# A change to a kernel

A Trainium2 kernel in raw Bass. Each change is traced through the code before it is run; then its result is given, and at the end why.

## The inputs

From the reference program:

~~~python
kernel_name = 'mk_lm_tower_d2_tok_ids768_r4_0a9972'
~~~

The reference program's inputs, by name, type and shape:

~~~text
x: int32 [32, 128]
L0_tok_emb_table: float32 [50257, 192]
L0_tok_ln_gamma: float32 [192]
L0_tok_ln_beta: float32 [192]
L0_attn_w_qkv: float32 [192, 576]
L0_attn_b_qkv: float32 [576]
L0_attn_w_proj: float32 [192, 192]
L0_attn_b_proj: float32 [192]
L0_ffn_Wqk: float32 [192, 384]
L0_ffn_bqk: float32 [384]
L0_ffn_Wv: float32 [3, 192, 64]
L0_ffn_bv: float32 [3, 64]
L0_ffn_conv_w: float32 [64, 1, 3]
L0_ffn_conv_b: float32 [64]
L0_ffn_glob: float32 [4, 64]
L0_ffn_pos_bias: float32 [64, 64]
L0_ffn_Wg1: float32 [192, 32]
L0_ffn_bg1: float32 [32]
L0_ffn_Wg2: float32 [32, 3]
L0_ffn_bg2: float32 [3]
L0_ffn_Wp: float32 [192, 192]
L0_ffn_bp: float32 [192]
L1_attn_ln_w: float32 [192]
L1_attn_w_comp: float32 [192, 128]
L1_attn_w_qkv: float32 [128, 576]
L1_attn_w_reso: float32 [128, 48]
L1_attn_qn_w: float32 [16]
L1_attn_kn_w: float32 [16]
L1_attn_w_outgate: float32 [128, 192]
L1_attn_head_decay: float32 [12]
L1_attn_temperature: float32 [1]
L1_attn_w_proj: float32 [192, 192]
L1_attn_memn_w: float32 [192]
L1_attn_ffn_ln_w: float32 [192]
L1_attn_w1: float32 [192, 512]
L1_attn_w2: float32 [192, 512]
L1_attn_w3: float32 [512, 192]
L1_ffn_ln1_g: float32 [192]
L1_ffn_ln1_b: float32 [192]
L1_ffn_in_proj_w: float32 [576, 192]
L1_ffn_in_proj_b: float32 [576]
L1_ffn_out_proj_w: float32 [192, 192]
L1_ffn_out_proj_b: float32 [192]
L1_ffn_ln2_g: float32 [192]
L1_ffn_ln2_b: float32 [192]
L1_ffn_router_w: float32 [8, 192]
L1_ffn_router_b: float32 [8]
L1_ffn_w1: float32 [8, 192, 768]
L1_ffn_b1: float32 [8, 768]
L1_ffn_w2: float32 [8, 768, 192]
L1_ffn_b2: float32 [8, 192]
~~~

## The kernel

This version passes the check below. Parts that the changes do not touch are left out, as marked.

~~~python
from contextlib import ExitStack
import concourse.bass as bass
import numpy as np
from concourse import mybir
F32 = mybir.dt.float32
BF16 = mybir.dt.bfloat16
I32 = mybir.dt.int32
U32 = mybir.dt.uint32
ALU = mybir.AluOpType
ACT = mybir.ActivationFunctionType
X = mybir.AxisListType.X
RMAX = bass.bass_isa.ReduceOp.max
RADD = bass.bass_isa.ReduceOp.add
P = 128
T = 32
D = 192
C = 96
H = 12
DH = 16
G = 4
# ... lines 21 to 24 left out
E, FF = 8, 768
# ... lines 26 to 30 left out
def per(g, n, k):
    return g * n + k
class Chain:
    def __init__(self, eng, sem):
        self.eng, self.sem, self.k = eng, sem, 0
    def step(self, ins):
        self.k += 1
        ins.then_inc(self.sem, 1)
        self.eng.wait_ge(self.sem, self.k)
# ... lines 40 to 45 left out
        return np.eye(P, dtype=np.float32)
# ... lines 47 to 74 left out
def tower(nc, a, out):
    with ExitStack() as ctx:
        def sb(name, shape, dt=F32):
            return ctx.enter_context(nc.sbuf_tensor(name, shape, dt))
        def sem(name):
            return ctx.enter_context(nc.semaphore(name))
        bank = [ctx.enter_context(nc.psum_tensor(f"bank{i}", [P, 512], F32)) for i in range(8)]
# ... lines 82 to 99 left out
        WK = sb("WK", [P, 9984])
        used = [0]
        def work(n, dt=F32, fresh=False):
# ... lines 103 to 105 left out
            at = used[0]
# ... lines 107 to 154 left out
        SX, RX, SW, RW, SP_, RP, SQ, RQ, SK, RK, SV, RV, XW, XWQ, XWK, SS, RSS, SA, AV, SO, RO, OW = range(22)
# ... lines 156 to 260 left out
        def vector_attn(v, ch):
# ... lines 262 to 367 left out
            def out_of(t):
                v.wait_ge(c_op, t + 1)
                ps = bank[4 + t % 2][:, 0:D]
# ... lines 371 to 412 left out
        def pool_attn(pool):
            def with_bias(g, b):
                r2 = tiles(resid[:, g * (G * D) + 2 * b * D:g * (G * D) + 2 * (b + 1) * D])
                nc.gpsimd.tensor_tensor(r2, r2, bprojb[:, :].unsqueeze(1).to_broadcast([P, 2, D]), ALU.add).then_inc(b_resid, 1)
# ... lines 417 to 426 left out
        def tensor_attn(pe):
# ... lines 428 to 444 left out
            def features(o, b, g):
                for c in range(2):
                    mm = nc.tensor.matmul(bank[b][:, :], wq[0:C, c, o * P:(o + 1) * P], tokens(xqT_all, g)[0:C, c, :],
                                          start=(c == 0), stop=(c == 1))
                return mm
# ... lines 450 to 484 left out
            for g in range(NG):
                qk = tokens(qk_all, g)
# ... lines 487 to 508 left out
            def scores(t):
                n, i = t // G, t % G
                qk = tokens(qk_all, n)
# ... lines 512 to 522 left out
            def times_v(t):
                pe.wait_ge(c_p, 4 * t + 4)
                if t >= 2:
                    pe.wait_ge(c_o, t - 1)
                ps = bank[4 + t % 2]
                vq = vq_all[:, t * D:(t + 1) * D]
                nc.tensor.matmul(ps[:, 0:D], ones_m128[:, :], vq, start=True, stop=False, skip_group_check=True)
                for j in range(4):
                    for k in range(3):
                        head = 4 * k + j
                        mm = nc.tensor.matmul(ps[:, head * DH:(head + 1) * DH], pq[:, (4 * t + j) % 16, k * P:(k + 1) * P],
                                              vq[:, head * DH:(head + 1) * DH], start=False,
                                              stop=(j == 3 and k == 2), skip_group_check=True)
                mm.then_inc(c_op, 1)
# ... lines 537 to 564 left out
        def scalar_attn(act):
# ... lines 566 to 571 left out
            for g in range(NG):
                for o in range(6):
# ... lines 574 to 577 left out
                    nc.scalar.activation(tq[:, o, :], bank[1 + r % 5][:, :], ACT.Identity, bias=bqk[:, o:o + 1],
                                         scale=col(XW)).then_inc(a_qk, 1)
# ... lines 580 to 626 left out
        W = Region(R2)
# ... lines 628 to 638 left out
        W = Region(R3)
        mw_qk_flat = W.take(2 * 6 * P)
        mw_qk, mw_v, mw_o = chunks2(mw_qk_flat), chunks2(W.take(2 * D)), chunks2(W.take(2 * D))
        m_rank = W.take(G * E)
        mb_qk = W.take(6)
        m_ln1g, m_ln1b, m_ln2g, m_ln2b, mw_r = W.take(2), W.take(2), W.take(2), W.take(2), chunks2(W.take(2 * E))
# ... lines 645 to 648 left out
        Q = Region(sb("routing", [P, T + 2 * E + 2 + P]))
        r_tok, r_base, r_run, r_dump, r_ones = Q.take(T), Q.take(E), Q.take(E), Q.take(2), Q.take(P)
# ... lines 651 to 709 left out
        for o in range(6):
            for j in range(4):
                at = D * (o // 3) + DH * (4 * (o % 3) + j)
# ... lines 713 to 726 left out
        M = 2
# ... lines 728 to 734 left out
        def in_turns(eng, first, second, over=lambda: None):
# ... lines 736 to 739 left out
        def in_turns_apart(eng, first, second, over=lambda: None, at_start=lambda: (), at_end=lambda: ()):
# ... lines 741 to 767 left out
        streams = [Own(), Own()]
# ... lines 769 to 785 left out
        def tiles_of(g, a):
            return tiles(resid[:, bass.ds((g * 2 + a.n) * (M * D), M * D)])
        def turn(a, src, b, ready):
            for c in range(2):
                for i in range(M):
                    mm = nc.tensor.transpose(a.bank[b][0:C, c * NM + i * P:c * NM + (i + 1) * P],
                                             src[:, i, c * C:(c + 1) * C], ident[:, :])
            mm.then_inc(ready, 1)
        def take_turned(a, b, dst, ready, scale=None, bias=None):
            if scale is None:
                nc.scalar.activation(dst[0:C], chunks2(a.bank[b][0:C, :]), ACT.Copy).then_inc(ready, 1)
                return
            for c in range(2):
                kw = {} if bias is None else {"bias": bias[0:C, c:c + 1]}
                ins = nc.scalar.activation(dst[0:C, c, :], a.bank[b][0:C, c * NM:(c + 1) * NM], ACT.Identity,
                                           scale=scale[0:C, c:c + 1], **kw)
            ins.then_inc(ready, 1)
# ... lines 803 to 825 left out
        def two(a, b):
            return tiles(a.bank[b][:, 0:M * D])
        def variances(v, ch, a, f, src):
            for i in range(M):
                ins = nc.vector.bn_stats(a.st[:, i, :], src[:, i, :])
            ch.step(ins)
            for i in range(M):
                ins = nc.vector.bn_aggr(a.mv[:, i, :], a.st[:, i, :])
            ch.step(ins)
            nc.vector.tensor_scalar(a.ve[:, 0:M], a.mv[:, :, 1], 1e-5, None, ALU.add).then_inc(f.var, 1)
        def normalised(v, a, f, src, dst, at):
            v.wait_ge(f.root, at)
# ... lines 838 to 845 left out
        def mean_squares(v, a, f, at):
            v.wait_ge(f.squared, at)
            nc.vector.tensor_scalar(a.ve[:, 0:M], a.mv[:, :, 0], 1.0 / D, 1e-6, ALU.mult, ALU.add).then_inc(f.var, 1)
        def roots(pool, a, f, at, n=M):
            pool.wait_ge(f.var, at)
            nc.gpsimd.tensor_tensor(a.rs[:, 0:n], a.ve[:, 0:n], mhalf[:, 0:n], ALU.pow).then_inc(f.root, 1)
# ... lines 852 to 855 left out
        pe_cleared, act_cleared, pool_cleared = [sem(n + "_cleared") for n in ("pe", "act", "pool")]
        def clear_share(eng, n, k):
            for s in [s for a in streams for s in a.sems[0:n]][k::4]:
# ... lines 859 to 909 left out
        def vector_f_1(v, ch, g, a, f):
            variances(v, ch, a, f, tiles_of(g, a))
            yield
            normalised(v, a, f, tiles_of(g, a), a.x, per(g, 1, 1)).then_inc(f.x, 1)
            yield
            v.wait_ge(f.qk, per(g, 3, 1))
# ... lines 916 to 922 left out
            v.wait_ge(f.v_p, per(g, 1, 1))
            nc.vector.tensor_tensor(a.vv, a.bank[2][:, 0:M * VG].rearrange("p (t n) -> p t n", t=M),
                                    fb_vg.unsqueeze(1).to_broadcast([P, M, VG]), ALU.add).then_inc(f.v, 1)
# ... lines 926 to 934 left out
            nc.vector.tensor_tensor(a.gt, a.gt, over_e(a.m4), ALU.subtract).then_inc(f.gate_in, 1)
        def vector_f_2(v, ch, g, a, f):
# ... lines 937 to 939 left out
            nc.vector.tensor_tensor(a.gt, a.ge, over_e(a.m4), ALU.mult).then_inc(f.gate_in, 1)
# ... lines 941 to 950 left out
            for i in range(M):
# ... lines 952 to 958 left out
                nc.vector.tensor_reduce(a.nm[:, i, :], a.s[:, i], X, ALU.max, negate=True).then_inc(f.rowmax, 1)
# ... lines 960 to 964 left out
            for i in range(M):
                v.wait_ge(f.exp, per(g, M, i + 1))
# ... lines 967 to 983 left out
        def tensor_f_1(pe, g, a, f):
            pe.wait_ge(f.x, per(g, 1, 1))
            turn(a, a.x, 0, f.xTp)
            pe.wait_ge(f.xT, per(g, 1, 1))
# ... lines 988 to 994 left out
            mm.then_inc(f.v_p, 1)
# ... lines 996 to 1003 left out
            pe.wait_ge(f.qk, per(g, 3, 3))
# ... lines 1005 to 1039 left out
        def scalar_f_1(act, g, a, f):
# ... lines 1041 to 1044 left out
            nc.scalar.activation(a.qkT[:, 0, :], a.bank[3][:, 0:NM], ACT.Identity, bias=fb_qk[:, 0:1]).then_inc(f.qk, 1)
            yield
            act.wait_ge(f.gate_in, per(g, 2, 1))
            nc.scalar.activation(a.ge, a.gt, ACT.Exp).then_inc(f.gate_exp, 1)
            act.wait_ge(f.qk_p, per(g, 3, 2))
            for o in range(2):
                ins = nc.scalar.activation(a.qkT[:, 2 + o, 0:P], a.bank[1][:, o * P:(o + 1) * P], ACT.Identity,
                                           bias=fb_qk[:, 2 + o:3 + o])
            ins.then_inc(f.qk, 1)
            act.wait_ge(f.qk_p, per(g, 3, 3))
            nc.scalar.activation(a.qkT[:, 1, :], a.bank[0][:, 0:NM], ACT.Identity, bias=fb_qk[:, 1:2]).then_inc(f.qk, 1)
        def scalar_f_2(act, g, a, f):
            act.wait_ge(f.gate_in, per(g, 2, 2))
            nc.scalar.activation(a.ge, a.gt, ACT.Exp).then_inc(f.gate_exp, 1)
            for i in range(M):
# ... lines 1060 to 1063 left out
                ins.then_inc(f.exp, 1)
# ... lines 1065 to 1141 left out
        l_s0, l_s1 = sem("l_s0"), sem("l_s1")
# ... lines 1143 to 1149 left out
        def heads(x):
            return x.rearrange("p (h d) -> p h d", d=DH)
# ... lines 1152 to 1228 left out
        def norm_stats(v, ch, g, a, f, eps):
# ... lines 1230 to 1236 left out
            nc.vector.scalar_tensor_tensor(out=a.ve[:, M:2 * M], in0=a.ve[:, 0:M], scalar=eps, in1=a.mv[:, :, 1],
                                           op0=ALU.mult, op1=ALU.add).then_inc(f.var, 1)
# ... lines 1239 to 1247 left out
        def vector_l_1(v, ch, g, a, f):
# ... lines 1249 to 1252 left out
            for i in range(M):
                v.wait_ge(f.cat, per(g, M, i + 1))
                ve = a.ve[:, 24 * i:24 * i + 24]
# ... lines 1256 to 1282 left out
            for i in range(M):
                v.wait_ge(f.features_exp, per(g, M, i + 1))
                w = slice(384 * i, 384 * i + 384)
                nc.vector.scalar_tensor_tensor(out=a.pad[:, i, :, 0:DH], in0=heads(a.a[:, w]), scalar=0.0,
                                               in1=heads(a.qk[:, w]), op0=ALU.max, op1=ALU.add).then_inc(f.pads, 1)
# ... lines 1288 to 1300 left out
            nc.vector.tensor_tensor(a.va[:, :, :, 0:DH], a.r.rearrange("p t (h d) -> p t h d", d=DH),
                                    a.z.unsqueeze(3).to_broadcast([P, M, H, DH]), ALU.mult).then_inc(f.value, 1)
# ... lines 1303 to 1308 left out
        def vector_l_2(v, ch, g, a, f):
            for i in range(M):
                v.wait_ge(f.out_p, per(g, M, i + 1))
                ps = a.bank[2 + i][:, 0:384].rearrange("p (h n) -> p h n", n=32)
# ... lines 1313 to 1325 left out
            nc.vector.tensor_tensor(a.x, a.x, a.xr, ALU.add).then_inc(f.x, 1)
# ... lines 1327 to 1333 left out
            ins.then_inc(f.ffn_in, 1)
# ... lines 1335 to 1359 left out
        def times_v(pe, g, a, f, i):
            pe.wait_ge(f.value, per(g, 1, 1))
            pe.wait_ge(f.decayed, per(g, 4 * M, 4 * M))
            for k in range(3):
                for j in range(4):
                    mm = nc.tensor.matmul(a.bank[i][32 * j:32 * j + 32, k * P:(k + 1) * P], a.va[:, i, 4 * k + j, :],
                                          a.p[:, 4 * i + j, k * P:(k + 1) * P], start=True, stop=True)
            mm.then_inc(f.oT_p, 1)
        def turned_back(pe, g, a, f, i):
            pe.wait_ge(f.oT, per(g, M, i + 1))
            for k in range(3):
                mm = nc.tensor.transpose(a.bank[2 + i][:, k * P:(k + 1) * P], a.ts[:, i, k, :], ident[:, :])
            mm.then_inc(f.out_p, 1)
# ... lines 1373 to 1382 left out
        def tensor_l_1(pe, g, a, f):
            pe.wait_ge(f.xr, per(g, 1, 1))
            turn(a, a.xr, 0, f.xT_p)
            yield
            pe.wait_ge(f.xT, per(g, 3, 1))
# ... lines 1388 to 1414 left out
        def tensor_l_2(pe, g, a, f):
            pe.wait_ge(f.xT, per(g, 3, 2))
            token_product(a, lw_proj, 1, f.proj_p)
            yield
            pe.wait_ge(f.ffn_in, per(g, 1, 1))
            turn_doubled(a, a.xr, 2, f.xT_p)
            pe.wait_ge(f.xT, per(g, 3, 3))
# ... lines 1422 to 1432 left out
        def scalar_l_rates(act):
            act.wait_ge(s_wf, 16 * len(loads_f + loads_l))
            nc.scalar.activation(l_ld, l_hd, ACT.Exp, scale=-1.0).then_inc(l_s1, 1)
# ... lines 1436 to 1445 left out
        def scalar_l_1(act, g, a, f):
            act.wait_ge(f.xT_p, per(g, 3, 1))
# ... lines 1448 to 1451 left out
            for i in range(M):
# ... lines 1453 to 1455 left out
                nc.scalar.activation(a.qk[:, i * 384:(i + 1) * 384], q[:, 0:384], ACT.Copy).then_inc(f.cat, 1)
# ... lines 1457 to 1465 left out
            nc.scalar.activation(a.z2, a.z, ACT.Sin, scale=float(np.pi / 4)).then_inc(f.gate_s, 1)
            act.wait_ge(f.gate_s, per(g, 1, 1))
            nc.scalar.activation(a.z2, a.z2, ACT.Square).then_inc(f.gate_t, 1)
            for i in range(M):
                act.wait_ge(f.features_in, per(g, M, i + 1))
                w = slice(384 * i, 384 * i + 384)
                nc.scalar.activation(a.qk[:, w], a.b[:, w], ACT.Exp).then_inc(f.features_exp, 1)
# ... lines 1473 to 1479 left out
            nc.scalar.activation(a.z, a.pz, ACT.Tanh, scale=0.125).then_inc(f.gate_t, 1)
            for i in range(M):
                act.wait_ge(f.oT_p, per(g, M, i + 1))
                nc.scalar.activation(a.ts[:, i, 0:3, :], a.bank[i][:, 0:384].rearrange("p (k n) -> p k n", k=3),
                                     ACT.Copy).then_inc(f.oT, 1)
# ... lines 1485 to 1488 left out
            act.wait_ge(f.xT_p, per(g, 3, 2))
            take_turned(a, 0, a.xT, f.xT)
        def scalar_l_2(act, g, a, f):
# ... lines 1492 to 1494 left out
            act.wait_ge(f.xT_p, per(g, 3, 3))
# ... lines 1496 to 1503 left out
        for a in streams:
            a.m_qk = take(6 * NM, 6)
            a.m_va = take(M * H * 32).rearrange("p (t h n) -> p t h n", t=M, h=H)
            a.m_ao, a.m_top = take(M * D, M), take(M * 384, M)
            a.m_e = take(M * 4 * 384).rearrange("p (t j n) -> p t j n", t=M, j=4)
            a.m_den = take(M * H, M)
            a.m_tT = chunks2(take(2 * NM))
            a.m_st, a.m_mv, a.m_ve, a.m_rs, a.m_nb = take(6 * M, M), take(2 * M, M), take(2 * M), take(2 * M), take(M)
        W = Region(R2)
        for a in streams:
            a.r_row = W.take(M * 2 * WID).rearrange("p (t n d) -> p t n d", t=M, n=2)
            a.r_lg, a.r_eg, a.r_left, a.r_is, a.r_sel, a.r_run, a.r_dest = [W.take(M * E).rearrange("p (t e) -> p t e", t=M)
                                                                         for _ in range(7)]
            a.r_one = [W.take(M * E).rearrange("p (t e) -> p t e", t=M) for _ in range(2)]
            a.r_max, a.r_top, a.r_at = W.take(M), [W.take(M) for _ in range(2)], W.take(2 * M).rearrange("p (n t) -> p n t", n=2)
            a.r_ati = W.take(2 * M).bitcast(I32).rearrange("p (n t) -> p n t", n=2)
        assert W.at <= l_at
        R2_used = W.at
        def m_signals(a):
            s = Own()
            s.n_var, s.n_root, s.x, s.late, s.xT_p, s.xT, s.qk_p, s.qk, s.v_p, s.scores, s.rowmax, s.top_p, s.topped, \
# ... lines 1525 to 1555 stand in the diff
                top = a.m_top[:, i, :].rearrange("p (k j s) -> p k j s", k=3, j=4)
# ... lines 1557 to 1666 stand in the diff
                f = m_signals(a)
                pool.wait_ge(f.n_var, per(g, 1, 1))
                nc.gpsimd.tensor_tensor(a.m_rs, a.m_ve, mhalf[:, 0:2 * M], ALU.pow).then_inc(f.n_root, 1)
            def root_of_attended(g, a, sent):
                f = m_signals(a)
                if sent:
                    pool.wait_ge(x_sc[a.n], per(g, 80, 0))
                pool.wait_ge(f.var, per(g, 1, 1))
                nc.gpsimd.tensor_tensor(a.rs[:, 0:M], a.ve[:, 0:M], mhalf[:, 0:M], ALU.pow).then_inc(f.root, 1)
            def send(g, a):
                f = m_signals(a)
                pool.wait_ge(f.r_dst, per(g, 1, 1))
                nc.gpsimd.tensor_tensor(still[:, 2 + a.n:3 + a.n], mhalf[:, 0:1], mhalf[:, 0:1], ALU.add)
                for i in range(M):
                    for n in range(2):
                        pool.indirect_dma_start(out=xs, out_offset=bass.IndirectOffsetOnAxis(
                            ap=a.r_ati[:, n, i:i + 1].bitcast(U32), axis=0), in_=a.r_row[:, i, n, :], in_offset=None
                        ).then_inc(x_sc[a.n], 16)
                pair = g * 2 + a.n
                pool.dma_start(acc[bass.ds(pair * (M * P), M * P), :].rearrange("(t p) d -> p t d", p=P),
                               tiles(resid[:, bass.ds(pair * (M * D), M * D)])).then_inc(x_sc[a.n], 16)
            def phase(S, T_, N_, L_, R):
                if L_:
                    root_of_rows(*L_)
                if T_:
                    root_of_attended(*T_, sent=T_[1].n == 0 and not (isinstance(T_[0], int) and T_[0] == 0))
                if R:
                    send(*R)
                    if R[1].n == 1:
                        pool.wait_ge(x_sc[1], per(R[0], 80, 80))
# ... lines 1697 to 1701 left out
        def tensor_m(pe):
            def scores(g, a, i, done, turned):
# ... lines 1704 to 1709 left out
                mm.then_inc(done, 1)
            def tops_turned(g, a, i):
                f = m_signals(a)
                pe.wait_ge(f.rowmax, per(g, 4 * M, (5, 8)[i]))
                for k in range(3):
                    mm = nc.tensor.transpose(a.bank[i][:, k * P:(k + 1) * P], a.m_top[:, i, k * P:(k + 1) * P], ident[:, :])
                mm.then_inc(f.top_p, 1)
            def times_v(g, a, i):
                f = m_signals(a)
                pe.wait_ge(f.exp, per(g, 4 * M, (5, 8)[i]))
                for k in range(3):
                    for j in range(4):
                        mm = nc.tensor.matmul(a.bank[i][32 * j:32 * j + 32, k * P:(k + 1) * P], a.m_va[:, i, 4 * k + j, :],
                                              a.m_e[:, i, j, k * P:(k + 1) * P], start=True, stop=True)
                mm.then_inc(f.oT_p, 1)
            def turned_back(g, a, i):
                f = m_signals(a)
                pe.wait_ge(f.oT, per(g, M, i + 1))
                for k in range(3):
                    mm = nc.tensor.transpose(a.bank[2 + i][:, k * P:(k + 1) * P], a.m_e[:, i, 0, k * P:(k + 1) * P],
                                             ident[:, :])
                mm.then_inc(f.pv_p, 1)
            def with_bias(x, w, out):
                for i in range(M):
                    n = w.shape[2]
                    nc.tensor.matmul(out[:, i * n:(i + 1) * n], x[0:C + 1, 0, i * P:(i + 1) * P], w[0:C + 1, 0, :],
                                     start=True, stop=False)
                    mm = nc.tensor.matmul(out[:, i * n:(i + 1) * n], x[0:C, 1, i * P:(i + 1) * P], w[0:C, 1, :],
                                          start=False, stop=True)
                return mm
            def features(a, n):
                f = m_signals(a)
                for o in (2 * n, 2 * n + 1):
                    mm = product(a, mw_qk, slice(o * P, (o + 1) * P), a.bank[(0, 1, 1)[n]][:, (o % 2) * NM:(o % 2 + 1) * NM])
                mm.then_inc(f.qk_p, 1)
            def positions(g, a, at):
                f = m_signals(a)
                pe.wait_ge(f.r_sel, per(g, 1, 1))
                nc.tensor.matmul(at, l_tri, a.r_sel.rearrange("p t e -> p (t e)"), start=True, stop=False)
                nc.tensor.matmul(at, r_ones, a.r_run.rearrange("p t e -> p (t e)"), start=False, stop=True).then_inc(f.r_pos_p, 1)
            def phase(S, T_, N_, L_, R):
                if S:
# ... lines 1752 to 1813 stand in the diff
            turn(streams[0], streams[0].hs, 0, f0.xT_p)
            pe.wait_ge(f0.xT, 1)
            features(streams[0], 1)
            features(streams[0], 0)
            pe.wait_ge(f0.qk, 1)
            features(streams[0], 2)
            pe.wait_ge(f0.qk, 2)
            with_bias(streams[0].xT, mw_v, streams[0].bank[0]).then_inc(f0.v_p, 1)
            in_phases(phase, pe)
        def scalar_m(act):
            def take_rows(g, a):
                f = m_signals(a)
                act.wait_ge(f.xT_p, per(g, 1, 1))
                take_turned(a, 0, a.xT, f.xT, scale=m_ln1g, bias=m_ln1b)
            def take_features(g, a, n):
                f = m_signals(a)
                act.wait_ge(f.qk_p, per(g, 3, n + 1))
                for o in ((2, 3), (0, 1), (4, 5))[n]:
                    kw = {"scale": DH ** -0.5} if o < 3 else {}
                    ins = nc.scalar.activation(a.m_qk[:, o, :], a.bank[(1, 0, 1)[n]][:, (o % 2) * NM:(o % 2 + 1) * NM],
                                               ACT.Identity, bias=mb_qk[:, o:o + 1], **kw)
                ins.then_inc(f.qk, 1)
            def take_values(g, a):
                f = m_signals(a)
                act.wait_ge(f.v_p, per(g, 1, 1))
                for i in range(M):
                    ins = nc.scalar.activation(a.m_va[:, i, :, 0:DH], heads(a.bank[0][:, i * D:(i + 1) * D]), ACT.Copy)
                ins.then_inc(f.qk, 1)
            def base(g, a):
                f = m_signals(a)
                for i in range(M):
                    ins = nc.scalar.activation(a.x[:, i, :], tiles_of(g, a)[:, i, :], ACT.Identity,
                                               bias=a.m_nb[:, i:i + 1], scale=a.m_rs[:, i:i + 1])
                ins.then_inc(f.late, 1)
            def exponentials(g, a, i):
                f = m_signals(a)
                act.wait_ge(f.scoresT, per(g, M, i + 1))
                for j in range(4):
                    nc.scalar.activation(a.m_e[:, i, j, :], a.bank[j][:, 0:384], ACT.Exp).then_inc(f.exp, 1)
            def take_out(g, a, i):
                f = m_signals(a)
                act.wait_ge(f.oT_p, per(g, M, i + 1))
                nc.scalar.activation(a.m_e[:, i, 0, :], a.bank[i][:, 0:384], ACT.Copy).then_inc(f.oT, 1)
            def take_attended(g, a):
                f = m_signals(a)
                act.wait_ge(f.T2_p, per(g, 1, 1))
                take_turned(a, 2, a.m_tT, f.T2)
            def rows_to_send(g, a):
                f = m_signals(a)
                act.wait_ge(f.ffn_in, per(g, 1, 1))
                for i in range(M):
                    nc.scalar.activation(a.r_row[:, i, :, 2:WID], a.xr[:, i, :].unsqueeze(1).to_broadcast([P, 2, D]), ACT.Copy)
# ... lines 1866 to 1901 stand in the diff
            take_rows(0, p0)
            for n in range(3):
                take_features(0, p0, n)
            take_values(0, p0)
            base(0, p0)
            in_phases(phase, act)
        NR = 2 * P
        NT = NR // P
        NP = T * P // NR
        NX = (2 * T * P + E * (NR - 1)) // NR
        B3 = 3
        assert NX % B3 == 0
        TURNS = NX // B3
        PAIRS = FC // 2
        XR = E * T * P + NR
        xs = nc.dram_tensor("moe_rows_in", (XR, WID), F32).ap()
        acc = nc.dram_tensor("moe_sum", (T * P + NR, D), F32).ap()
        W = Region(R1)
# ... lines 1920 to 1923 left out
        x_T, x_in = [chunks2(W.take(2 * NR)) for _ in range(B3)], [h.take(NT * (WID + HE)).rearrange("p (t d) -> p t d", t=NT)
# ... lines 1925 to 1927 left out
        W = Region(R3[:, R3_used:])
# ... lines 1929 to 1938 left out
        x_sel_r, x_pos_p, x_read, x_dup, x_turned, x_xT, x_up, x_gelu, x_dn, x_out, x_add, x_end_st, s_zero = [
            sem("x_" + n) for n in ("sel", "pos_p", "read", "dup", "turned", "xT", "up", "gelu", "dn", "out", "add", "end_st",
                                    "zero")]
        x_w, x_x = [[sem(f"x_{n}{b}") for b in range(B3)] for n in ("w", "x")]
        x_sc = [sem(f"x_sc{b}") for b in range(2)]
# ... lines 1944 to 2048 left out
        def tensor_x(pe):
            pe.wait_ge(x_sel_r, 1)
            nc.tensor.matmul(bank[0][:, 400:400 + E], r_ones, r_run, start=True, stop=True).then_inc(x_pos_p, 1)
# ... lines 2052 to 2104 left out
        def scalar_x(act):
            def take_rows(g, h):
                act.wait_ge(x_turned, per(g, B3, h + 1))
                for c in range(2):
                    ins = nc.scalar.activation(x_T[h][:, c, :], bank[6][:, c * NR:(c + 1) * NR], ACT.Identity,
                                               scale=x_ln2g[:, c:c + 1], bias=x_ln2b[:, c:c + 1])
                ins.then_inc(x_xT, 1)
            def group_of(g, h, more):
                for p in range(PAIRS):
                    act.wait_ge(x_up, per(g, B3 * PAIRS, h * PAIRS + p + 1))
                    for n in range(2):
                        q = p + PAIRS * n
                        ins = nc.scalar.activation(x_hid[q], bank[(0, 2, 0)[p] + n][:, 0:NR], ACT.Gelu,
                                                   bias=xb_1[h][:, q:q + 1])
# ... lines 2119 to 2129 left out
        def _(sp):
# ... lines 2131 to 2145 left out
            for o in range(6):
                for j in range(4):
                    at = D * (o // 3) + DH * (4 * (o % 3) + j)
# ... lines 2149 to 2153 left out
        def _(v):
# ... lines 2155 to 2183 left out
        def _(pool):
# ... lines 2185 to 2214 left out
        def _(pe):
            tensor_attn(pe)
        @block.scalar
        def _(act):
            for g in range(NG):
                act.wait_ge(n2_shift, g + 1)
                for i in range(G):
                    ins = nc.scalar.activation(rows_of(R3, g)[:, i, :], rows_of(resid, g)[:, i, :], ACT.Identity,
                                               bias=shift2[:, g % 2, i:i + 1], scale=rs2[:, 2 + g % 2, i:i + 1])
# ... lines 2224 to 2246 left out
    return run(nc, [arrays], core_ids=[0]).results[0]["out_0"]
~~~

## The check

Each version is built for the chip and then run in the instruction-level simulator with its race detector on. The run must end, and the outputs must be finite and agree with the reference within bounds. A version can fail by a data race, a semaphore race, a deadlock, NaN or inf, wrong values, a read of memory that it has not written, or a refusal by the build. The simulator fills memory that was never written with NaN and refuses most reads of bytes that still belong to an earlier tile.

## Change 1, to the kernel above

~~~diff
--- before.py
+++ after.py
@@ -1525,31 +1525,56 @@
                 s.scoresT, s.exp, s.oT_p, s.oT, s.pv_p, s.out, s.T2_p, s.T2, s.proj_p, s.var, s.root, s.ffn_in, s.T3_p, \
                 s.T3, s.router_p, s.r_lg, s.r_eg, s.r_sel, s.r_pos_p, s.r_pos, s.r_dst = a.sems[0:34]
             return s
+        def other(a):
+            return streams[1 - a.n]
         def over_e8(x):
             return x.unsqueeze(2).to_broadcast([P, M, E])
         def vector_m(v, ch):
+            def mark(ins):
+                ch.k += 1
+                ins.then_inc(ch.sem, 1)
+                return ch.k
+            def need(k):
+                v.wait_ge(ch.sem, k)
+            def weave(main, *fill):
+                for _ in main:
+                    for x in fill:
+                        next(x, None)
+            def run(x):
+                for _ in x:
+                    pass
             def normed_twice(g, a, first=False):
                 f = m_signals(a)
                 if not first:
                     v.wait_ge(f.late, per(g, 1, 0))
                 for i in range(M):
-                    ins = nc.vector.bn_stats(a.m_st[:, i, :], tiles_of(g, a)[:, i, :])
-                ch.step(ins)
+                    k = mark(nc.vector.bn_stats(a.m_st[:, i, :], tiles_of(g, a)[:, i, :]))
+                    yield
+                need(k)
                 for i in range(M):
                     ins = nc.vector.bn_aggr(a.m_mv[:, i, :], a.m_st[:, i, :])
-                ch.step(ins)
-                ch.step(nc.vector.tensor_scalar(a.m_ve[:, 0:M], a.m_mv[:, :, 1], 1e-5, None, ALU.add))
+                k = mark(ins)
+                yield
+                need(k)
+                k = mark(nc.vector.tensor_scalar(a.m_ve[:, 0:M], a.m_mv[:, :, 1], 1e-5, None, ALU.add))
+                yield
+                need(k)
                 nc.vector.scalar_tensor_tensor(out=a.m_ve[:, M:2 * M], in0=a.m_ve[:, 0:M], scalar=1e-5, in1=a.m_mv[:, :, 1],
                                                op0=ALU.mult, op1=ALU.add).then_inc(f.n_var, 1)
+                yield
             def rows_of_pair(g, a):
                 f = m_signals(a)
                 v.wait_ge(f.n_root, per(g, 1, 1))
                 nc.vector.scalar_tensor_tensor(out=a.m_nb, in0=a.m_mv[:, :, 0], scalar=-1.0, in1=a.m_rs[:, 0:M],
                                                op0=ALU.mult, op1=ALU.mult)
+                yield
                 for i in range(M):
                     ins = nc.vector.tensor_scalar(a.hs[:, i, :], tiles_of(g, a)[:, i, :], a.m_mv[:, i, 0:1],
                                                   a.m_rs[:, M + i:M + i + 1], ALU.subtract, ALU.mult)
+                    if i < M - 1:
+                        yield
                 ins.then_inc(f.x, 1)
+                yield
             def row_tops(g, a, i):
                 f = m_signals(a)
                 v.wait_ge(f.scores, per(g, M, i + 1))
@@ -1557,110 +1582,160 @@
                 for j in range(4):
                     nc.vector.tensor_reduce(top[:, :, j, DH], a.bank[j][:, 0:384].rearrange("p (k n) -> p k n", k=3), X,
                                             ALU.max, negate=True).then_inc(f.rowmax, 1)
-            def tops_into_queries(g, a, i):
-                f = m_signals(a)
-                v.wait_ge(f.top_p, per(g, M, i + 1))
-                q = a.m_qk[:, 0:3, i * P:(i + 1) * P]
-                nc.vector.tensor_tensor(q, a.bank[i][:, 0:384].rearrange("p (k n) -> p k n", k=3), q,
-                                        ALU.add).then_inc(f.topped, 1)
-            def divided(g, a, i):
-                f = m_signals(a)
-                v.wait_ge(f.pv_p, per(g, M, i + 1))
-                ps = a.bank[2 + i][:, 0:384].rearrange("p (h n) -> p h n", n=32)
-                ch.step(nc.vector.reciprocal(a.m_den[:, i, :], ps[:, :, DH]))
-                nc.vector.tensor_tensor(heads(a.m_ao[:, i, :]), ps[:, :, 0:DH],
-                                        a.m_den[:, i, :].unsqueeze(2).to_broadcast([P, H, DH]), ALU.mult).then_inc(f.out, 1)
+                    yield
+            def tops_into_queries(g, a):
+                f = m_signals(a)
+                for i in range(M):
+                    v.wait_ge(f.top_p, per(g, M, i + 1))
+                    q = a.m_qk[:, 0:3, i * P:(i + 1) * P]
+                    nc.vector.tensor_tensor(q, a.bank[i][:, 0:384].rearrange("p (k n) -> p k n", k=3), q,
+                                            ALU.add).then_inc(f.topped, 1)
+                    yield
+            def divided(g, a):
+                f = m_signals(a)
+                ps = [a.bank[2 + i][:, 0:384].rearrange("p (h n) -> p h n", n=32) for i in range(M)]
+                done = []
+                for i in range(M):
+                    v.wait_ge(f.pv_p, per(g, M, i + 1))
+                    done.append(mark(nc.vector.reciprocal(a.m_den[:, i, :], ps[i][:, :, DH])))
+                    yield
+                for i in range(M):
+                    need(done[i])
+                    nc.vector.tensor_tensor(heads(a.m_ao[:, i, :]), ps[i][:, :, 0:DH],
+                                            a.m_den[:, i, :].unsqueeze(2).to_broadcast([P, H, DH]), ALU.mult).then_inc(f.out, 1)
+                    yield
             def attended(g, a):
                 f = m_signals(a)
                 v.wait_ge(f.late, per(g, 1, 1))
                 v.wait_ge(f.proj_p, per(g, 1, 1))
-                ch.step(nc.vector.tensor_tensor(a.x, a.x, two(a, 3), ALU.add))
-                variances(v, ch, a, f, a.x)
+                k = mark(nc.vector.tensor_tensor(a.x, a.x, two(a, 3), ALU.add))
+                yield
+                need(k)
+                for i in range(M):
+                    k = mark(nc.vector.bn_stats(a.st[:, i, :], a.x[:, i, :]))
+                    yield
+                need(k)
+                for i in range(M):
+                    ins = nc.vector.bn_aggr(a.mv[:, i, :], a.st[:, i, :])
+                k = mark(ins)
+                yield
+                need(k)
+                nc.vector.tensor_scalar(a.ve[:, 0:M], a.mv[:, :, 1], 1e-5, None, ALU.add).then_inc(f.var, 1)
+                yield
             def routed_rows(g, a):
                 f = m_signals(a)
                 normalised(v, a, f, a.x, a.xr, per(g, 1, 1)).then_inc(f.ffn_in, 1)
+                yield
                 nc.vector.tensor_tensor(tiles_of(g, a), tiles_of(g, a), a.x, ALU.add)
+                yield
             def logits(g, a):
                 f = m_signals(a)
                 v.wait_ge(f.router_p, per(g, 1, 1))
-                lg = a.bank[3][:, 384:384 + M * E].rearrange("p (t e) -> p t e", t=M)
-                ch.step(nc.vector.tensor_reduce(a.r_max, lg, X, ALU.max))
+                lg = other(a).bank[3][:, 0:M * E].rearrange("p (t e) -> p t e", t=M)
+                k = mark(nc.vector.tensor_reduce(a.r_max, lg, X, ALU.max))
+                yield
+                need(k)
                 nc.vector.tensor_tensor(a.r_lg, lg, over_e8(a.r_max), ALU.subtract).then_inc(f.r_lg, 1)
-            def picked(g, a, n):
-                f = m_signals(a)
-                if n == 0:
-                    v.wait_ge(f.r_eg, per(g, 1, 1))
-                left = (a.r_eg, a.r_left)[n]
-                one = a.r_one[n]
-                ch.step(nc.vector.tensor_reduce(a.r_top[n], left, X, ALU.max))
-                ch.step(nc.vector.tensor_tensor(a.r_is, left, over_e8(a.r_top[n]), ALU.is_ge))
-                ch.step(nc.vector.tensor_tensor(a.r_is, a.r_is, m_rank[:, 0:E].unsqueeze(1).to_broadcast([P, M, E]), ALU.mult))
-                ch.step(nc.vector.tensor_reduce(a.r_max, a.r_is, X, ALU.max))
-                ch.step(nc.vector.tensor_tensor(one, a.r_is, over_e8(a.r_max), ALU.is_equal))
-                if n == 0:
-                    ch.step(nc.vector.scalar_tensor_tensor(out=a.r_left, in0=one, scalar=-2.0, in1=a.r_eg, op0=ALU.mult,
-                                                           op1=ALU.add))
-                    return
+            def picked(g, a):
+                f = m_signals(a)
+                v.wait_ge(f.r_eg, per(g, 1, 1))
+                for n in range(2):
+                    left, one = (a.r_eg, a.r_left)[n], a.r_one[n]
+                    k = mark(nc.vector.tensor_reduce(a.r_top[n], left, X, ALU.max))
+                    yield
+                    need(k)
+                    k = mark(nc.vector.tensor_tensor(a.r_is, left, over_e8(a.r_top[n]), ALU.is_ge))
+                    yield
+                    need(k)
+                    k = mark(nc.vector.tensor_tensor(a.r_is, a.r_is, m_rank[:, 0:E].unsqueeze(1).to_broadcast([P, M, E]),
+                                                     ALU.mult))
+                    yield
+                    need(k)
+                    k = mark(nc.vector.tensor_reduce(a.r_max, a.r_is, X, ALU.max))
+                    yield
+                    need(k)
+                    k = mark(nc.vector.tensor_tensor(one, a.r_is, over_e8(a.r_max), ALU.is_equal))
+                    yield
+                    need(k)
+                    if n == 0:
+                        k = mark(nc.vector.scalar_tensor_tensor(out=a.r_left, in0=one, scalar=-2.0, in1=a.r_eg, op0=ALU.mult,
+                                                                op1=ALU.add))
+                        yield
+                        need(k)
                 nc.vector.tensor_copy(a.r_run[:, 0, :], r_run)
-                ch.step(nc.vector.tensor_tensor(a.r_sel, a.r_one[0], a.r_one[1], ALU.add))
-                ch.step(nc.vector.tensor_tensor(a.r_run[:, 1, :], r_run, a.r_sel[:, 0, :], ALU.add))
-                nc.vector.tensor_tensor(r_run, a.r_run[:, 1, :], a.r_sel[:, 1, :], ALU.add).then_inc(f.r_sel, 1)
-            def weighed(g, a):
-                ch.step(nc.vector.tensor_tensor(a.r_max, a.r_top[0], a.r_top[1], ALU.add))
-                ch.step(nc.vector.reciprocal(a.r_max, a.r_max))
+                k = mark(nc.vector.tensor_tensor(a.r_sel, a.r_one[0], a.r_one[1], ALU.add))
+                yield
+                need(k)
+                k = mark(nc.vector.tensor_tensor(a.r_run[:, 1, :], r_run, a.r_sel[:, 0, :], ALU.add))
+                yield
+                need(k)
+                k = mark(nc.vector.tensor_tensor(r_run, a.r_run[:, 1, :], a.r_sel[:, 1, :], ALU.add))
+                yield
+                need(k)
+                k = mark(nc.vector.tensor_tensor(a.r_max, a.r_top[0], a.r_top[1], ALU.add))
+                nc.vector.tensor_copy(a.r_row[:, :, :, 0],
+                                      r_tok[:, bass.ds((g * 2 + a.n) * M, M)].unsqueeze(2).to_broadcast([P, M, 2])
+                                      ).then_inc(f.r_sel, 1)
+                yield
+                need(k)
+                k = mark(nc.vector.reciprocal(a.r_max, a.r_max))
+                yield
+                need(k)
                 for n in range(2):
                     nc.vector.tensor_tensor(a.r_row[:, :, n, 1], a.r_top[n], a.r_max, ALU.mult)
-                nc.vector.tensor_copy(a.r_row[:, :, :, 0],
-                                      r_tok[:, bass.ds((g * 2 + a.n) * M, M)].unsqueeze(2).to_broadcast([P, M, 2]))
+                    yield
             def placed(g, a, at):
                 f = m_signals(a)
                 v.wait_ge(f.r_pos_p, per(g, 1, 1))
-                ch.step(nc.vector.tensor_tensor(a.r_dest, at.rearrange("p (t e) -> p t e", t=M),
-                                                r_base.unsqueeze(1).to_broadcast([P, M, E]), ALU.add))
+                k = mark(nc.vector.tensor_tensor(a.r_dest, at.rearrange("p (t e) -> p t e", t=M),
+                                                 r_base.unsqueeze(1).to_broadcast([P, M, E]), ALU.add))
+                yield
                 for n in range(2):
+                    need(k)
+                    ins = nc.vector.tensor_tensor(a.r_is, a.r_dest, a.r_one[n], ALU.mult)
                     if n == 0:
-                        ins = nc.vector.tensor_tensor(a.r_is, a.r_dest, a.r_one[n], ALU.mult).then_inc(f.r_pos, 1)
+                        ins.then_inc(f.r_pos, 1)
+                        yield
                         v.wait_ge(f.r_pos, per(g, 1, 1))
                     else:
-                        ch.step(nc.vector.tensor_tensor(a.r_is, a.r_dest, a.r_one[n], ALU.mult))
-                    ch.step(nc.vector.tensor_reduce(a.r_at[:, n], a.r_is, X, ALU.add))
+                        k = mark(ins)
+                        yield
+                        need(k)
+                    k = mark(nc.vector.tensor_reduce(a.r_at[:, n], a.r_is, X, ALU.add))
+                    yield
+                need(k)
                 nc.vector.tensor_copy(a.r_ati, a.r_at).then_inc(f.r_dst, 1)
+                yield
             def phase(S, T_, N_, L_, R):
+                r = picked(*R) if R else iter(())
+                l = normed_twice(*L_) if L_ else iter(())
                 if S:
-                    row_tops(*S, 0)
+                    run(row_tops(*S, 0))
+                if R:
+                    run(logits(*R))
+                if S:
+                    weave(row_tops(*S, 1), r)
                 if T_:
-                    divided(*T_, 0)
-                    divided(*T_, 1)
-                if R:
-                    picked(*R, 0)
+                    weave(divided(*T_), r)
                 if S:
-                    row_tops(*S, 1)
-                if R:
-                    picked(*R, 1)
+                    weave(tops_into_queries(*S), r)
+                if T_:
+                    weave(attended(*T_), r, l)
+                run(r)
+                run(l)
+                if T_:
+                    run(routed_rows(*T_))
+                p = placed(*R, other(R[1]).bank[2][:, 0:M * E]) if R else iter(())
                 if L_:
-                    normed_twice(*L_, first=False)
-                if S:
-                    tops_into_queries(*S, 0)
-                    tops_into_queries(*S, 1)
-                if T_:
-                    attended(*T_)
-                if R:
-                    weighed(*R)
-                if L_:
-                    rows_of_pair(*L_)
-                if R:
-                    placed(*R, (T_ or R)[1].bank[2][:, 0:M * E])
-                if T_:
-                    routed_rows(*T_)
-                    logits(*T_)
+                    weave(rows_of_pair(*L_), p)
+                run(p)
             for a in streams:
                 nc.vector.memset(a.xT[C:C + 1, 0, :], 1.0)
                 nc.vector.memset(a.m_tT[C:C + 1, 0, :], 1.0)
             v.wait_ge(s_pad, 6)
-            normed_twice(0, streams[0], first=True)
-            rows_of_pair(0, streams[0])
-            normed_twice(0, streams[1], first=True)
-            rows_of_pair(0, streams[1])
+            for a in streams:
+                run(normed_twice(0, a, first=True))
+                run(rows_of_pair(0, a))
             in_phases(phase, v, lambda: chain_over(ch))
         def pool_m(pool):
             def root_of_rows(g, a):
@@ -1752,62 +1827,68 @@
                     g, a = S
                     f = m_signals(a)
                     pe.wait_ge(f.qk, per(g, 4, 4))
-                    if not isinstance(g, int) or g > 0:
-                        pe.wait_ge(f.r_lg, per(g, 1, 0))
                     scores(g, a, 0, f.scores, False)
+                if R:
+                    gr, c = R
+                    fr = m_signals(c)
+                    if T_:
+                        pe.wait_ge(m_signals(T_[1]).exp, per(T_[0], 4 * M, 8))
+                    pe.wait_ge(fr.ffn_in, per(gr, 1, 1))
+                    turn(other(c), c.xr, 2, fr.T3_p)
                 if T_:
-                    turned_back(*T_, 0)
-                    turned_back(*T_, 1)
-                if N_:
-                    gn, b = N_
-                    fn = m_signals(b)
-                    pe.wait_ge(fn.x, per(gn, 1, 1))
-                    turn(b, b.hs, 0, fn.xT_p)
+                    gt, b = T_
+                    ft = m_signals(b)
+                    times_v(*T_, 0)
+                    times_v(*T_, 1)
+                if R:
+                    pe.wait_ge(fr.T3, per(gr, 1, 1))
+                    with_bias(c.m_tT, mw_r, other(c).bank[3]).then_inc(fr.router_p, 1)
                 if S:
                     pe.wait_ge(f.rowmax, per(g, 4 * M, 4))
                     scores(g, a, 1, f.scores, False)
+                if N_:
+                    gn, n = N_
+                    fn = m_signals(n)
+                    pe.wait_ge(fn.x, per(gn, 1, 1))
+                    if T_:
+                        pe.wait_ge(ft.oT, per(gt, M, 1))
+                    turn(n, n.hs, 0, fn.xT_p)
                 if T_:
-                    gt, b = T_
-                    ft = m_signals(b)
+                    turned_back(*T_, 0)
+                    if R:
+                        pe.wait_ge(fr.r_lg, per(gr, 1, 1))
+                    turned_back(*T_, 1)
+                if N_:
+                    pe.wait_ge(fn.xT, per(gn, 1, 1))
+                    features(n, 1)
+                if T_:
                     pe.wait_ge(ft.out, per(gt, M, M))
                     turn(b, b.m_ao, 2, ft.T2_p)
-                if N_:
-                    pe.wait_ge(fn.xT, per(gn, 1, 1))
-                    features(N_[1], 1)
+                if S:
+                    tops_turned(*S, 0)
+                    tops_turned(*S, 1)
                 if T_:
                     pe.wait_ge(ft.T2, per(gt, 1, 1))
                     with_bias(b.m_tT, mw_o, b.bank[3]).then_inc(ft.proj_p, 1)
-                if S:
-                    tops_turned(*S, 0)
-                    tops_turned(*S, 1)
                 if N_:
-                    features(N_[1], 0)
-                if R:
-                    positions(*R, (b if T_ else R[1]).bank[2][:, 0:M * E])
+                    features(n, 0)
                 if S:
                     pe.wait_ge(f.topped, per(g, M, M))
                     scores(g, a, 0, f.scoresT, True)
                 if N_:
                     pe.wait_ge(fn.qk, per(gn, 4, 1))
-                    features(N_[1], 2)
+                    features(n, 2)
+                    pe.wait_ge(fn.qk, per(gn, 4, 2))
+                    with_bias(n.xT, mw_v, n.bank[0]).then_inc(fn.v_p, 1)
+                if R:
+                    positions(*R, other(c).bank[2][:, 0:M * E])
                 if S:
                     pe.wait_ge(f.exp, per(g, 4 * M, 4))
                     scores(g, a, 1, f.scoresT, True)
                 if T_:
-                    pe.wait_ge(ft.ffn_in, per(gt, 1, 1))
-                    if R:
-                        pe.wait_ge(m_signals(R[1]).r_pos, per(R[0], 1, 1))
-                    turn(b, b.xr, 2, ft.T3_p)
-                if S:
-                    times_v(*S, 0)
-                if N_:
-                    pe.wait_ge(fn.qk, per(gn, 4, 2))
-                    with_bias(N_[1].xT, mw_v, N_[1].bank[0]).then_inc(fn.v_p, 1)
-                if S:
-                    times_v(*S, 1)
-                if T_:
-                    pe.wait_ge(ft.T3, per(gt, 1, 1))
-                    with_bias(b.m_tT, mw_r, b.bank[3][:, 384:384 + M * E]).then_inc(ft.router_p, 1)
+                    pe.wait_ge(ft.var, per(gt, 1, 1))
+                if R:
+                    pe.wait_ge(fr.r_pos, per(gr, 1, 1))
             pe.wait_ge(s_pad, 6)
             f0 = m_signals(streams[0])
             pe.wait_ge(f0.x, 1)
@@ -1866,36 +1947,36 @@
             def take_routed(g, a):
                 f = m_signals(a)
                 act.wait_ge(f.T3_p, per(g, 1, 1))
-                take_turned(a, 2, a.m_tT, f.T3, scale=m_ln2g, bias=m_ln2b)
+                take_turned(other(a), 2, a.m_tT, f.T3, scale=m_ln2g, bias=m_ln2b)
             def logit_exponentials(g, a):
                 f = m_signals(a)
                 act.wait_ge(f.r_lg, per(g, 1, 1))
                 nc.scalar.activation(a.r_eg, a.r_lg, ACT.Exp).then_inc(f.r_eg, 1)
             def phase(S, T_, N_, L_, R):
+                if R:
+                    take_routed(*R)
+                if T_:
+                    take_out(*T_, 0)
+                    take_out(*T_, 1)
+                if R:
+                    logit_exponentials(*R)
                 if N_:
                     take_rows(*N_)
+                    take_features(*N_, 0)
                 if T_:
                     take_attended(*T_)
                 if N_:
-                    take_features(*N_, 0)
                     take_features(*N_, 1)
                 if S:
                     exponentials(*S, 0)
                 if N_:
                     take_features(*N_, 2)
+                if N_:
+                    take_values(*N_)
                 if S:
                     exponentials(*S, 1)
                 if T_:
                     rows_to_send(*T_)
-                    take_routed(*T_)
-                if S:
-                    take_out(*S, 0)
-                if N_:
-                    take_values(*N_)
-                if S:
-                    take_out(*S, 1)
-                if T_:
-                    logit_exponentials(*T_)
                 if N_:
                     base(*N_)
             p0 = streams[0]
~~~

### Trace

1. The hunks, in order.
 - `vector_m`: `other`, `mark`, `need`, `weave` and `run` added. `normed_twice`, `rows_of_pair`, `row_tops`, `divided`, `attended`, `routed_rows`, `logits`, `picked` and `placed` become generators, and `weighed` folds into `picked`. Logits are read from `other(a).bank[3][:, 0:16]`.
 - Vector `phase`: `logits(*R)` now runs for R (it ran for T_). Order: row tops, logits, weaves, `routed_rows`, then `rows_of_pair` with `placed`.
 - `tensor_m` `phase`: `times_v` moves from S to T_; the router turn and product move from T_ to R, into `other(c)` banks 2 and 3. End waits on `ft.var` and `fr.r_pos` are added; the S wait on `f.r_lg` goes.
 - `scalar_m`: `take_routed` reads `other(a)` bank 2. `take_routed` and `logit_exponentials` become R work at the head of the phase, `take_out` becomes T_ work, and `base(*N_)` stays last.

2. Which stream each role has. The prologue prepares features for streams[0] only (pair 0), and normed rows for pairs 0 and 1. Phase 0 is therefore S = pair 0, N_ = pair 1, L_ = pair 2; T_ lags S by one pair and R by two. In a middle phase k = 4: S = 4 (stream 0), T_ = 3 (stream 1), N_ = 5 (stream 1), L_ = 6 (stream 0), R = 2 (stream 0). `in_phases` itself is left out, but the printed uses fit only this. T_ and N_ share a stream, and `other(c)` is T_'s stream.

3. Do PE's new bank uses collide on stream 1? `pe.wait_ge(m_signals(T_[1]).exp, per(T_[0], 4 * M, 8))` frees all four banks. The turn fills bank 2, and ACT empties it before `fr.T3`. Router output goes to bank 3, where `logits` reads it. `turned_back(*T_, 0)` writes bank 2 after T3, and `turned_back(*T_, 1)` writes bank 3 after `fr.r_lg`. The T2 turn waits `ft.out` = 2, and proj waits T2. `positions` writes bank 2 after T2. The end waits on `ft.var` and `fr.r_pos` cover the bank 3 and bank 2 readers before the next S. Those banks are closed.

4. Banks 0 and 1 of that stream: `times_v` waits exp 5 and 8. The hs turn into bank 0 waits `oT` 1, and `features(n, 1)` into bank 1 follows `turned_back(*T_, 1)`, which waits oT 2. `features(n, 0)` follows `fn.xT`, `features(n, 2)` follows qk 1, and values follow qk 2. These close by printed waits.

5. Does a cycle of waits arise? PE: scores 0, T3 turn, times_v, T3, router, rowmax 4, scores 1, oT, r_lg, xT, out, T2, topped, qk. ACT: take_routed, take_out, logit exponentials, take_rows, features 0, attended. Vector: row tops 0, logits (router_p, issued before PE waits rowmax 4), row tops 1 with `picked` (r_eg from ACT), divided, tops, attended. Each wait has its producer earlier. `positions` needs `r_sel`, and `run(r)` comes before `placed` on Vector. Pool's root_of_rows needs `n_var`, which Vector emits in the weave with `attended`, before `normalised` waits for the root. No cycle is found.

6. SBUF moved across phases. `m_e` of stream 1 now lives from S in phase 3, and `m_va` from N_ in phase 2, to T_ in phase 4. `take_values(*N_)` overwrites stream 1's `m_va` in phase 4. It waits v_p, issued on PE after both `times_v`, and the Trainium skill's TensorE page says matmuls complete in program order. `m_tT` of stream 0 is overwritten by `take_routed` after T3_p, issued after phase 3's proj product. Both close.

7. Do the chains inside `picked` keep their hazards? Marks of 1 each and `need(k)` precede each dependent read; r_left is needed before the second round. The copy into `a.r_row[:, :, :, 0]` increments r_sel, and `r_dst` comes later on the same engine, ahead of `send`. Closed.

8. Now `a.x`. `attended` updates stream 1's `a.x` for pair 3; `routed_rows` then does:
 `normalised(v, a, f, a.x, a.xr, per(g, 1, 1)).then_inc(f.ffn_in, 1)` and afterwards
 `nc.vector.tensor_tensor(tiles_of(g, a), tiles_of(g, a), a.x, ALU.add)`, with no increment. The add reads `a.x` of stream 1.
 ACT, at the end of the same phase, runs `base(*N_)`: `nc.scalar.activation(a.x[:, i, :], tiles_of(g, a)[:, i, :], ...)` for pair 5, the same stream 1 and the same buffer `a.x`. Which wait puts this write behind the add?

9. ACT's waits in phase 4 before `base`: T3_p (pair 2), oT_p (pair 3), r_lg (pair 2), xT_p and qk_p (pair 5), T2_p (pair 3), scoresT (pair 4), v_p (pair 5), and in `rows_to_send`, `ffn_in` (pair 3). `base` has no wait of its own. The latest Vector event among these is `ffn_in`, fired by `normalised`, one instruction before the add. In the earlier text ACT ran `logit_exponentials(*T_)` before `base`, waiting on pair 3's `r_lg`, which Vector emitted in `logits(*T_)` after the add; that wait closed the hazard. The new `logit_exponentials(*R)` concerns pair 2 and sits near the head.

10. Could another path order it? PE's end waits on `var` and `r_pos` follow the products that ACT waits for, so they reach ACT only in the next phase. Pool's root comes before `normalised`. The two copies in `rows_to_send` merely delay ACT. The Trainium skill's overview says engines run in parallel and synchronize only through semaphores, so elapsed time is no order. The add's read of `a.x` and `base`'s write are unordered.

11. First trips: phase 0 has no T_. Phase 1 has T_ = pair 0 and N_ = pair 2, both stream 0, so the pair of accesses appears there first. It recurs while N_ exists; the last phases without N_ lack it.

12. Ranking: banks, chains and waits hold. The unordered read and write of `a.x` exists on every schedule with both T_ and N_. Values may come out right, because two ACT copies stand in front. The forecast is a data race report on `a.x` between Vector's residual add and ACT's `base`.

Verdict before the run: it fails with a data race (chance of passing: 10 in 100).

### Result

The version failed with a data race.

~~~text
RaceCondition: Single-core race (core 0)
WRITE(WK) without proper synchronization with prior op READ(WK) which is DVE instruction #3032, but this WRITE is only synchronized with DVE instructions through #3031.
Prior Instruction I-3462 : DVE TensorTensor out=[dt.float32@resid_set:[[6144, 128], [1, 384]]] in=[dt.float32@resid_set:[[6144, 128], [1, 384]], dt.float32@WK_set+384:[[9984, 128], [1, 384]]] op=AluOpType.add 
Current Instruction I-11869 : ACT Activation out=[dt.float32@WK_set+384:[[9984, 128], [1, 192]]] in=[dt.float32@resid_set+768:[[6144, 128], [1, 192]], dt.float32@WK_set+8336:[[9984, 128], [1, 1]], dt.float32@WK_set+8332:[[9984, 128], [1, 1]], 0] func=ActivationFunctionType.Identity 
~~~

## Trying a fix

Steps 8 to 10 found this fault: READ #3032 is the residual add in `routed_rows`, the WRITE at `WK_set+384` is `base`, and DVE #3031 is `normalised`, which carries `ffn_in`. ACT already waits `ffn_in` in `rows_to_send`, so the add itself should carry that increment.

~~~diff
--- before.py
+++ after.py
@@ -1625,7 +1625,7 @@
             def routed_rows(g, a):
                 f = m_signals(a)
-                normalised(v, a, f, a.x, a.xr, per(g, 1, 1)).then_inc(f.ffn_in, 1)
+                normalised(v, a, f, a.x, a.xr, per(g, 1, 1))
                 yield
-                nc.vector.tensor_tensor(tiles_of(g, a), tiles_of(g, a), a.x, ALU.add)
+                nc.vector.tensor_tensor(tiles_of(g, a), tiles_of(g, a), a.x, ALU.add).then_inc(f.ffn_in, 1)
                 yield
             def logits(g, a):
~~~

`ffn_in` still rises once per pair, so every count holds. Its completion now covers both the write of `a.xr` and the last read of `a.x`, and `rows_to_send` waits for it just before `base`. The add waits for nothing new, so no cycle arises. The remaining risk is a second fault that the first report hid, in the moved bank uses or in left-out lines; the printed waits on banks, `m_tT`, `r_row` and `hs` appear to hold. Chance of passing: 85 in 100.

The patched version passed the check.

The run confirms that the increment on the add removes the report and that no second fault shows; the patched version was not run on a chip. The patch cures the fault. It gives up the overlap of the copies in `rows_to_send`, which need only `a.xr`, with the residual add. A separate signal from the add, awaited just before `base`, would keep that overlap.

## Why change 1 failed

The rule comes from the Trainium skill's overview: engines synchronize only through semaphores, and unsynced concurrent access to the same memory is a real hazard. An increment on a Vector compute instruction covers that instruction and the earlier compute instructions in Vector's queue, not the next one; the message counts in the same way, through #3031.

Before the change, `logit_exponentials(*T_)` stood ahead of `base` and waited for an `r_lg` that Vector emitted after the add. A chip is exposed too: a late add would take pair 2's rows. Whether the two intervening copies always hide it was not run.

The trace in hindsight. The forecast was right, and by the real cause. Steps 8 to 10 decided it. Step 11 placed the first occurrence at T_ = pair 0 and N_ = pair 2: the message's `resid_set` offsets 0 and 768, at M * D = 384 columns per pair, confirm it.

Step 2 inferred the roles because `in_phases` is left out; the message agrees with it on T_ and N_. Step 1 misstates two details: `other` is defined before `vector_m`, not in it, and the wait on `r_pos` is not new but moved from before the T3 turn. Neither touches the cause. The patched version changes only which instruction carries `ffn_in`, so its pass supports the bank, chain and deadlock closings of steps 3 to 7 in the simulator.

To carry over. When a wait moves to another pipeline stage, list every buffer reuse it also ordered. Check that an increment still waited on sits on the last reader of the buffer or on an instruction ordered after it, not on one before it.
